# A change to a kernel

A Trainium2 kernel in raw Bass. Each change is traced through the code before it is run; then its result is given, and at the end why.

## The inputs

From the reference program:

~~~python
kernel_name = 'mk_adj_preln_d2_adj_r2_c76716'
_drawn_inputs = setup_inputs
def setup_inputs(seed: int=0):
    np.random.seed(seed)
    _w = jnp.asarray
    def _rec_inputs():
        import jax
        import jax.numpy as jnp
        _gk = jax.random.key(seed)
        x = -0.000929 + 1 * jax.random.normal(jax.random.fold_in(_gk, 1), (4096, 128), jnp.float32)
        _a = jax.random.bernoulli(jax.random.fold_in(_gk, 2), 0.00195312, (4096, 4096))
        _a = jnp.logical_or(_a, jnp.swapaxes(_a, -1, -2))
        _a = jnp.logical_or(_a, jnp.eye(4096, dtype=bool))
        adj = _a.astype(jnp.int32)
        return (x, adj)
    x, adj = _rec_inputs()
    def _L0_gnn_setup():
        import jax, jax.numpy as jnp
        import numpy as np
        from jax import lax
        N = 4096
        D = 128
        CHUNK = 128
        key = jax.random.key(seed)
        k1, k2 = jax.random.split(key)
        x = jax.random.normal(k1, (N, D), dtype=jnp.float32)
        adj = jax.random.randint(k2, (N, N), 0, 2, dtype=jnp.int32)
        return {'x': x, 'adj': adj}
    _L0_gnn_all = _L0_gnn_setup()
    _L0_gnn_in = {k: v for k, v in _L0_gnn_all.items() if k in ()}
    del _L0_gnn_all
    def _L1_gnn_setup():
        import jax, jax.numpy as jnp
        import numpy as np
        N = 4096
        D_IN = 128
        D_OUT = 128
        ALPHA = 0.2
        NEG = -9000000000000000.0
        key = jax.random.key(seed)
        k1, k2, k3, k4 = jax.random.split(key, 4)
        input = jax.random.normal(k1, (N, D_IN), dtype=jnp.float32)
        adj = jax.random.randint(k2, (N, N), 0, 2, dtype=jnp.int32)
        lim_w = 1.414 * np.sqrt(6.0 / (D_IN + D_OUT))
        W = jax.random.uniform(k3, (D_IN, D_OUT), jnp.float32, -lim_w, lim_w)
        lim_a = 1.414 * np.sqrt(6.0 / (2 * D_OUT + 1))
        a = jax.random.uniform(k4, (2 * D_OUT, 1), jnp.float32, -lim_a, lim_a)
        return {'input': input, 'adj': adj, 'W': W, 'a': a}
    _L1_gnn_all = _L1_gnn_setup()
    _L1_gnn_in = {k: v for k, v in _L1_gnn_all.items() if k in ('W', 'a')}
    del _L1_gnn_all
    return {'x': x, 'adj': adj, 'L1_gnn_W': _L1_gnn_in['W'], 'L1_gnn_a': _L1_gnn_in['a']}
def setup_inputs(seed=0):
    import zlib
    import numpy as np
    out = dict(_drawn_inputs(seed))
    spreads = {}
    factors = {}
    for name, (base, spread) in spreads.items():
        noise = np.random.default_rng([zlib.crc32(name.encode()), seed]).standard_normal(out[name].shape)
        drawn = base * np.exp(spread * noise) if base else spread * noise
        out[name] = jnp.asarray(drawn.astype(out[name].dtype))
    for name, factor in factors.items():
        out[name] = (out[name] * factor).astype(out[name].dtype)
    return out
~~~

## The kernel

This version passes the check below. Parts that the changes do not touch are left out, as marked.

~~~python
import math
import concourse.bass as bass
from concourse import mybir
from contextlib import ExitStack
F32, F16, I32 = mybir.dt.float32, mybir.dt.float16, mybir.dt.int32
ALU, ACT, AX = mybir.AluOpType, mybir.ActivationFunctionType, mybir.AxisListType
P = 128
N = 4096
D = 128
C = N // P
TI = 512
TILES = N // TI
ROWS = TI // P
PAIR = 2
STEPS = C // PAIR
UNIT = 4
UNITS = STEPS // UNIT
UCOLS = UNIT * PAIR * P
W = PAIR * TI
MARK = 1024.0
HSCALE = 4096.0
ONE_BITS = 15360.0
QUAD = 4
SUBSETS = 1 << QUAD
GROUPS = C // QUAD
WORDS = GROUPS * P
SLOTS = 8
FETCHES = 6
NG = 4
MID = 64.5
EPS = 1e-5
FAR = 2.0 ** 93
ALPHA = 0.2
TINY = 1e-18
STEEP_LOG = 32.0
STEEP = math.exp(STEEP_LOG)
def gnn_two_layers(nc, x, adj, w, a, out):
    ctx = ExitStack()
    with ctx:
        def sb(name, shape, dt, at=None):
            return (at or ctx).enter_context(nc.sbuf_tensor(name, shape, dt))
        ident_h = sb("ident_h", [P, P], F16)
        ident32 = sb("ident32", [P, P], F32)
        order_w = sb("order_w", [P, P], F16)
        x_rows = x.rearrange("(c p) d -> p c d", p=P)
        out_rows = out.rearrange("(c p) d -> p c d", p=P)
        edge_units = nc.dram_tensor("edge_units", (TILES * UNITS * P, UNIT * W), F16).ap()
        subset_max = nc.dram_tensor("subset_max", (SUBSETS * WORDS, D), F32).ap()
        w_in, x1_in = ctx.enter_context(nc.semaphore("w_in")), ctx.enter_context(nc.semaphore("x1_in"))
        w_sb = sb("w_sb", [P, D + 1], F32)
        a12 = sb("a12", [P, 2], F32)
        x1 = sb("x1", [P, C, D], F32)
        with ExitStack() as maxima:
            best = sb("best", [P, N], F32, maxima)
            left = sb("left", [P, C, D], F32, maxima)
            entry = sb("entry", [P, C, FETCHES], I32, maxima)
            found = sb("found", [P, NG, FETCHES, D], F32, maxima)
            with ExitStack() as layer0:
                h_hi = sb("h_hi", [P, C, D], F16, layer0)
                h_lo = sb("h_lo", [P, C, D], F16, layer0)
                bit_w = sb("bit_w", [P, QUAD, P], F16, layer0)
                word = sb("word", [P, GROUPS, P], F16, layer0)
                layers(nc, adj, x_rows, w, a, edge_units, subset_max, out_rows, w_sb, a12, w_in, x1, x1_in, h_hi, h_lo, ident_h, ident32, order_w, bit_w, word,
                       best, left, entry, found)
def wait_apart(eng, sem, value, passed):
    eng.wait_ge(sem, value)
    eng.sem_inc(passed, 1)
def layers(nc, adj, x_rows, w, a, edge_units, subset_max, out_rows, w_sb, a12, w_in, hs, x1_in, h_hi, h_lo, ident_h, ident32, order_w, bit_w, word,
           best, left, entry, found):
    ctx = ExitStack()
    with ctx:
        sb = lambda name, shape, dt: ctx.enter_context(nc.sbuf_tensor(name, shape, dt))
        ps = lambda name, shape, dt: ctx.enter_context(nc.psum_tensor(name, shape, dt))
        sem = lambda name: ctx.enter_context(nc.semaphore(name))
        PAIRS = TILES * STEPS
        LAG = 6
        RESTS = 6
        KEEP = 2
        KEPT = 3
        STAGES = 4
        LOADS = PAIRS // KEEP
        AHEAD = 4
        KCOLS = KEEP * PAIR * P
# ... lines 84 to 86 left out
        depth = sb("depth", [P, 4, W], F16)
        first = sb("first", [P, 4, W], F16)
        second = sb("second", [P, 4, W], F16)
        rest = sb("rest", [P, RESTS, W], F16)
        acc = sb("acc", [P, 2, W], F32)
        keys = sb("keys", [P, 2, ROWS, WORDS], F32)
# ... lines 93 to 101 left out
        flip_ps, flip_i, key_ps = late_ps[:, 0:TI].bitcast(F16), late_ps[:, 0:TI].bitcast(I32), late_ps[:, TI:W]
        HALF = C // 2
        EIGHTH = C // 8
        QUARTER = C // 4
# ... lines 106 to 108 left out
        diff_i, diff = lent[:, WORDS:WORDS + P].bitcast(I32), lent[:, WORDS + P:WORDS + 2 * P]
        x_stats = lent[:, WORDS + 2 * P:WORDS + 2 * P + 6 * C].rearrange("p (c s) -> p c s", s=6)
        x_mom = lent[:, WORDS + 4 * P:WORDS + 4 * P + 2 * C].rearrange("p (c s) -> p c s", s=2)
        x_std, x_rstd, x_eps = lent[:, WORDS + 5 * P:WORDS + 5 * P + C], lent[:, WORDS + 6 * P:WORDS + 6 * P + C], lent[:, WORDS + 7 * P:WORDS + 7 * P + 1]
        x_in = [sem(f"x_in{i}") for i in range(4)]
        iotas, x_var, x_root, x_step = sem("iotas"), sem("x_var"), sem("x_root"), sem("x_step")
        hs_ready, hi_ready, lo_ready = sem("hs_ready"), sem("hi_ready"), sem("lo_ready")
        lo_first = sem("lo_first")
        landed = [sem(f"landed{i}") for i in range(STAGES)]
        kept = [sem(f"kept{i}") for i in range(KEPT)]
        consts_made = sem("consts_made")
        flipped, edge_ready, ordered = sem("flipped"), sem("edge_ready"), sem("ordered")
        first_ready, depth_ready, second_ready, rest_ready = sem("first_ready"), sem("depth_ready"), sem("second_ready"), sem("rest_ready")
        picked, raised = sem("picked"), sem("raised")
        digested, keyed, folded = sem("digested"), sem("keyed"), sem("folded")
        topped, entry_ready, halved, reduced = sem("topped"), sem("entry_ready"), sem("halved"), sem("reduced")
        gathered = [[sem(f"gathered{i}_{k}") for k in range(2)] for i in range(NG)]
        chained, cleared = sem("subset_joined"), sem("subset_cleared")
        saved = [sem(f"saved{i}") for i in range(4)]
        saved_one = sem("saved_one")
        over_ready = sem("over_ready")
        again_go, again_in, again_sel, again_pick, again_max = (sem("again_" + e) for e in ("go", "in", "sel", "pick", "max"))
        apart_pe, apart_dve, apart_sp = (sem("apart_" + e) for e in ("pe", "dve", "sp"))
        anew_x, anew_rows, anew_mom, anew_std, anew_scaled, anew_h, anew_col, anew_moved, anew_step = (
            sem("anew_" + e) for e in ("x", "rows", "mom", "std", "scaled", "h", "col", "moved", "step"))
        CHAINS = ((3, 1, 2), (7, 3, 4), (15, 7, 8), (11, 3, 8), (5, 1, 4), (13, 5, 8), (6, 2, 4), (14, 6, 8), (9, 1, 8), (10, 2, 8), (12, 4, 8))
        SINGLES = {1: 0, 2: 1, 4: 2, 8: 3}
        subset_rows = subset_max.rearrange("(m p g) d -> m p g d", p=P, g=GROUPS)
        one_of = lambda b: hs.rearrange("p (g b) d -> p b g d", b=QUAD)[:, b, :, :]
        spare = lambda i: keys[:, 1, i, :].rearrange("p (g d) -> p g d", d=D)
        slot_of = {m: i % 4 for i, (m, _, _) in enumerate(CHAINS)}
        many_of = lambda m: one_of(SINGLES[m]) if m in SINGLES else spare(slot_of[m])
        GR = C // ROWS
        LAST = GR - 1
        PARTS = ((0, 1), (1, 2), (2, 4), (4, 6), (6, LAST), (LAST, GR))
        TRIO = 3
        ORDER = [(q, c) for lo, hi in ((0, 2),) + PARTS[2:] for q in range(TRIO) for c in range(lo * ROWS, hi * ROWS)]
        ORDER += [(q, c) for q in range(TRIO, TILES) for c in range(C)]
        PLACE = {at: n for n, at in enumerate(ORDER)}
        ENDS = [PLACE[q, C - 1] for q in range(TILES)]
        LOADED = list(dict.fromkeys(q * UNITS + c // (UNIT * PAIR) for q, c in ORDER))
        UNIT_AT = {m: k for k, m in enumerate(LOADED)}
        UNIT_END = [max(n for n, (q, c) in enumerate(ORDER) if q * UNITS + c // (UNIT * PAIR) == m) for m in LOADED]
        HALVED = (PAIRS - 1 - STEPS - 2 - LAG) // QUAD + 1
        EDGES = 4
        WEIGHTS = 6
        ALL = TILES * C
        PER = UNIT * PAIR
        x1, h, h_t = hs, left, best
# ... lines 158 to 166 left out
        def carve(cols):
            marks[0] += cols
            return room[:, marks[0] - cols:marks[0]]
# ... lines 170 to 178 left out
        APART = TI // 2
        THIRD = 136
# ... lines 181 to 215 left out
        with nc.Block() as block:
            @block.sync
            def _(sp):
                def load(n):
                    q, u = n // (STEPS // KEEP), n % (STEPS // KEEP)
                    sp.dma_start(stage[:, n % STAGES, :, :],
                                 adj[q * TI:(q + 1) * TI, u * KCOLS:(u + 1) * KCOLS].rearrange("(r p) j -> p r j", p=P)).then_inc(landed[n % STAGES], 16)
                def keep(n):
                    at, m = n % KEPT * KEEP, n * KEEP // UNIT
                    to = n * KEEP % UNIT * W
                    sp.wait_ge(edge_ready, (n + 1) * KEEP)
                    sp.dma_start(edge_units[m * P:(m + 1) * P, to:to + KEEP * W],
                                 edge_t[:, at:at + KEEP, :].rearrange("p s n -> p (s n)")).then_inc(kept[n % KEPT], 16)
                for i in range(4):
                    sp.dma_start(xs[:, i * QUARTER:(i + 1) * QUARTER, :], x_rows[:, i * QUARTER:(i + 1) * QUARTER, :]).then_inc(x_in[i], 16)
                for n in range(STAGES):
                    load(n)
                sp.dma_start(w_sb[:, 0:D], w).then_inc(w_in, 16)
                sp.dma_start(a12[:, 0:1], a[0:D, :]).then_inc(w_in, 16)
                sp.dma_start(a12[:, 1:2], a[D:2 * D, :]).then_inc(w_in, 16)
                for n in range(LOADS):
                    if n + STAGES < LOADS:
# ... lines 238 to 240 left out
                    if n == UNITS * 4:
                        sp.wait_ge(chained, len(CHAINS))
                        sp.wait_ge(saved_one, 64)
                        sp.dma_start(hs[:, :, :], x_rows).then_inc(x1_in, 16)
                for i in range(KEPT):
                    sp.wait_ge(kept[i], 16 * len(range(i, LOADS, KEPT)))
                for m in range(EDGES):
                    sp.wait_ge(flipped, (LOADS - STAGES + m + 1) * KEEP)
                    at = LOADED[m]
                    sp.dma_start(units[:, m, :], edge_units[at * P:(at + 1) * P, :]).then_inc(edge_in[m], 16)
                for m in range(EDGES, TILES * UNITS):
                    at = LOADED[m]
                    sp.wait_ge(made, UNIT_END[m - EDGES] + 1)
                    sp.dma_start(units[:, m % EDGES, :], edge_units[at * P:(at + 1) * P, :]).then_inc(edge_in[m % EDGES], 16)
                q = TILES - 1
                sp.wait_ge(last_done, 1)
                sp.dma_start(out_rows[:, q * ROWS:(q + 1) * ROWS, :], low[:, q % 2, :, :]).then_inc(last_stored, 16)
                sp.wait_ge(last_stored, 16)
                sp.wait_ge(stored[0], 16 * (TILES // 2))
# ... lines 260 to 262 left out
                with sp.If(redo > 0):
                    sp.dma_start(hs[:, :, :], x_rows).then_inc(anew_x, 16)
                    with sp.Fori(0, TILES) as q:
                        with sp.Fori(0, UNITS) as u:
                            with sp.Fori(0, UNIT * PAIR) as k:
                                wait_apart(sp, again_go, (q * UNITS + u) * (UNIT * PAIR) + k + 1, apart_sp)
                                sp.dma_start(edge_t[:, 0, 0:TI], edge_units[bass.ds((q * UNITS + u) * P, P), bass.ds(k * TI, TI)]).then_inc(again_in, 16)
                    with sp.Fori(0, C) as r:
                        wait_apart(sp, redo_go, r + 1, passed_sp)
                        sp.dma_start(rows_i, adj[bass.ds(r * P, P), :]).then_inc(redo_in, 16)
                        wait_apart(sp, redo_done, r + 1, passed_sp)
                        sp.dma_start(out_rows[:, bass.ds(r, 1), :], low[:, 0, 0:1, :]).then_inc(redo_out, 16)
                    sp.wait_ge(redo_out, 16 * C)
                sp.end_ifs()
            @block.gpsimd
            def _(pool):
# ... lines 279 to 281 left out
                for i in range(2, 8):
                    pool.wait_ge(hi_ready, i // 2 + 1)
                    part = slice(i * EIGHTH, (i + 1) * EIGHTH)
                    nc.gpsimd.tensor_tensor(h_lo[:, part, :], hs[:, part, :], h_hi[:, part, :], ALU.subtract).then_inc(lo_ready, 1)
                pool.wait_ge(hs_ready, 4)
                for m, b in SINGLES.items():
# ... lines 288 to 298 left out
                for n in range(C):
                    if n == LAST * ROWS - 2:
                        pool.wait_ge(folded, LAST)
                        pool.wait_ge(w_in, 48)
                        nc.gpsimd.tensor_scalar(a_wide[:, D:2 * D], ones[:, :], a12[:, 0:1], None, ALU.mult).then_inc(wide_made, 1)
                        nc.gpsimd.tensor_scalar(a_wide[:, 0:D], ones[:, :], a12[:, 1:2], None, ALU.mult).then_inc(wide_made, 1)
                    pool.wait_ge(entry_ready, n + 1)
                    if n >= NG:
                        pool.wait_ge(reduced, n - NG + 1)
                    for s in range(FETCHES):
                        if n < LAST * ROWS - 1:
                            pool.wait_ge(raised, 2 * (STEPS + 2 + QUAD * n) + 4 + s)
                        else:
                            b, t = (n, s - 2) if s >= 2 else (n - 1, FETCHES + s - 2)
# ... lines 313 to 315 left out
                def cut(q):
# ... lines 317 to 319 left out
                    al, ll = att[:, q % 2, :, :], low[:, q % 2, :, :]
                    nc.gpsimd.tensor_scalar(ll, al, 0.0, None, ALU.min).then_inc(low_made, 1)
                    nc.gpsimd.tensor_scalar(al, al, 0.0, -1.0, ALU.max, ALU.add).then_inc(kept_made, 1)
                    pool.wait_ge(kept_made, q + 1)
                    nc.gpsimd.tensor_tensor(al, al, x1[:, q * ROWS:(q + 1) * ROWS, :], ALU.add).then_inc(summed_up, 1)
                    pool.wait_ge(summed_up, q + 1)
                    pool.wait_ge(low_exp, q + 1)
                    nc.gpsimd.tensor_tensor(ll, ll, al, ALU.add).then_inc(finished, 1)
                    pool.wait_ge(finished, q + 1)
                    nc.gpsimd.dma_start(out_rows[:, q * ROWS:(q + 1) * ROWS, :], ll).then_inc(stored[q % 2], 16)
                for q in range(TILES - 1):
                    cut(q)
            @block.scalar
            def _(act):
                def edges(g):
                    act.wait_ge(flipped, g + 1)
                    n = g // KEEP
                    if g % KEEP == 0 and n >= KEPT:
                        act.wait_ge(kept[n % KEPT], 16 * (n // KEPT))
                    nc.scalar.activation(edge_t[:, g % (KEPT * KEEP), :].bitcast(I32), flip_i[:, :], ACT.Copy, scale=ONE_BITS).then_inc(edge_ready, 1)
                def select(g):
                    act.wait_ge(ordered, g + 1)
                    if g >= 4:
                        act.wait_ge(picked, 2 * g - 7)
                        act.wait_ge(second_ready, g // 2 - 1)
                        act.wait_ge(rest_ready, g // 2 - 1)
                    nc.scalar.activation(first[:, g % 4, :], order_ps[:, :], ACT.Relu, scale=-1.0, bias=1.0 - MARK).then_inc(first_ready, 1)
                    nc.scalar.activation(depth[:, g % 4, :], order_ps[:, :], ACT.Abs, bias=MARK - MID).then_inc(depth_ready, 1)
                def key(n):
                    q, g = n // GROUPS, n % GROUPS
                    if n == GROUPS:
                        for i in range(4):
                            act.wait_ge(saved[i], 48)
                    if g == 0 and q >= 2:
                        act.wait_ge(topped, ROWS * (q - 1))
                    act.wait_ge(digested, 2 * n + 2)
                    nc.scalar.activation(keys[:, q % 2, :, g * P:(g + 1) * P], key_ps[:, :].rearrange("p (r w) -> p r w", w=P), ACT.Copy).then_inc(keyed, 1)
                def spread(i):
                    half = slice(i * HALF, (i + 1) * HALF)
                    act.wait_ge(x_var, i + 1)
                    nc.scalar.activation(x_std[:, half], x_mom[:, half, 1], ACT.Sqrt, bias=x_eps).then_inc(x_root, 1)
                def high(i):
                    part = slice(i * QUARTER, (i + 1) * QUARTER)
                    act.wait_ge(hs_ready, i + 1)
                    nc.scalar.activation(h_hi[:, part, :], hs[:, part, :], ACT.Copy).then_inc(hi_ready, 1)
                def move(g):
                    act.wait_ge(col_put, g + 1)
                    nc.scalar.activation(group(h_t, g), col_ps(g)[:, :], ACT.Copy).then_inc(col_took, 1)
                def root(i):
                    lo, hi = PARTS[i]
                    act.wait_ge(mom_made, i + 1)
                    nc.scalar.activation(std[:, lo * ROWS:hi * ROWS], mom[:, lo * ROWS:hi * ROWS, 1], ACT.Sqrt, bias=eps[:, :]).then_inc(std_made, 1)
                def normalise(i):
                    lo, hi = PARTS[i]
                    act.wait_ge(scaled, i + 1)
                    for g in range(lo, hi):
                        for c in range(g * ROWS, (g + 1) * ROWS):
                            nc.scalar.activation(h[:, c, :], x1[:, c, :], ACT.Relu, scale=rstd[:, c:c + 1], bias=shift[:, c:c + 1]).then_inc(h_made, 1)
                        if g > lo:
                            move(g - 1)
# ... lines 380 to 388 left out
                select(1)
                edges(3)
                select(2)
                high(2)
                high(3)
                for g in range(PAIRS):
                    if g % 2 == 0 and g >= 4:
                        key(g // 2 - 2)
                    if g + 3 < PAIRS:
                        select(g + 3)
                    if g + AHEAD < PAIRS:
                        edges(g + AHEAD)
                    if g == PAIRS - 4:
                        act.wait_ge(small_put, 1)
                        nc.scalar.activation(w_t[:, :], wt_ps, ACT.Copy).then_inc(small_took, 1)
                    if g == PAIRS - 3:
                        act.wait_ge(small_put, 2)
                        nc.scalar.activation(w_sb[:, D:D + 1], wa_ps[:, 0:1], ACT.Copy).then_inc(small_took, 1)
                        nc.scalar.activation(wa[:, :], wa_ps, ACT.Copy).then_inc(small_took, 1)
                    if g == PAIRS - 2:
                        root(0)
                        normalise(0)
                key(PAIRS // 2 - 2)
                move(0)
                root(1)
                key(PAIRS // 2 - 1)
                def curve(g):
                    act.wait_ge(wh_put, g + 1)
                    nc.scalar.activation(slope[:, g * ROWS:(g + 1) * ROWS], t_of(g), ACT.Exp, scale=1.0 - ALPHA, bias=shifts[:, 0:1])
                    nc.scalar.activation(gain[:, g * ROWS:(g + 1) * ROWS], t_of(g), ACT.Exp, scale=ALPHA, bias=shifts[:, 1:2]).then_inc(curves, 1)
                    nc.scalar.activation(wh[:, g * ROWS:(g + 1) * ROWS, D], t_of(g), ACT.Exp, scale=ALPHA, bias=shifts[:, 1:2]).then_inc(wh_last, 1)
                def bound(q):
                    if q >= 4:
                        act.wait_ge(made, ENDS[q - 4] + 1)
                    act.wait_ge(source_put, q + 1)
                    nc.scalar.activation(limit[:, q % 4, :], source_ps(q)[:, :], ACT.Exp, scale=ALPHA - 1.0, bias=shifts[:, 0:1]).then_inc(limited, 1)
                def gather_wh(g):
                    act.wait_ge(curves, g + 1)
                    for c in range(g * ROWS, (g + 1) * ROWS):
                        nc.scalar.activation(wh[:, c, 0:D], wh_of(g, c % ROWS), ACT.Copy, scale=gain[:, c:c + 1]).then_inc(wh_made, 1)
                def norm(q):
                    act.wait_ge(rden_made, q + 1)
                    if q >= 2:
                        act.wait_ge(finished, q - 1)
                    for b in range(ROWS):
                        r = q * ROWS + b
                        nc.scalar.activation(att[:, q % 2, b, :], out_ps(q, b)[:, 0:D], ACT.Copy, scale=rden[:, r:r + 1]).then_inc(normed, 1)
                    if q == TILES - 1:
                        act.wait_ge(last_low, 1)
                    else:
                        act.wait_ge(low_made, q + 1)
                    nc.scalar.activation(low[:, q % 2, :, :], low[:, q % 2, :, :], ACT.Exp).then_inc(low_exp, 1)
# ... lines 441 to 469 left out
                with act.If(redo > 0):
                    act.wait_ge(anew_mom, 1)
                    nc.scalar.activation(std, mom[:, :, 1], ACT.Sqrt, bias=eps[:, :]).then_inc(anew_std, 1)
                    act.wait_ge(anew_scaled, 1)
                    for c in range(C):
                        nc.scalar.activation(h[:, c, :], x1[:, c, :], ACT.Relu, scale=rstd[:, c:c + 1], bias=shift[:, c:c + 1]).then_inc(anew_h, 1)
                    for g in range(GR):
                        act.wait_ge(anew_col, g + 1)
                        nc.scalar.activation(group(h_t, g), banks[g][:, :], ACT.Copy).then_inc(anew_moved, 1)
                    for g in range(GR):
                        act.wait_ge(redo_put, 10 + g)
                        nc.scalar.activation(wh[:, g * ROWS:(g + 1) * ROWS, 0:D], banks[g][:, :].rearrange("p (c d) -> p c d", d=D), ACT.Copy).then_inc(redo_wh, 1)
                    with act.Fori(0, C) as r:
                        wait_apart(act, redo_shift, r + 1, passed_act)
                        nc.scalar.activation(score, score, ACT.Exp, bias=top[:, 1:2]).then_inc(redo_exp, 1)
                        wait_apart(act, redo_low, r + 1, passed_act)
                        nc.scalar.activation(low[:, 0, 0, :], low[:, 0, 0, :], ACT.Exp).then_inc(redo_lexp, 1)
                act.end_ifs()
            @block.tensor
            def _(pe):
# ... lines 490 to 503 left out
                def rank(g):
                    pe.wait_ge(edge_ready, g + 1)
                    if g >= 1:
                        pe.wait_ge(depth_ready, g)
                    for c in range(PAIR):
                        last = nc.tensor.matmul(order_ps[:, c * TI:(c + 1) * TI], order_w[:, :], edge_t[:, g % (KEPT * KEEP), c * TI:(c + 1) * TI],
                                                start=True, stop=True)
                    last.then_inc(ordered, 1)
                def pick(g, k):
                    p = g % STEPS
                    if k == 0:
                        pe.wait_ge(first_ready, g + 1)
                        if g < STEPS // 4:
                            pe.wait_ge(lo_first, 1)
                        elif g < STEPS:
                            pe.wait_ge(lo_ready, g * PAIR // EIGHTH - 1)
                    else:
                        pe.wait_ge(second_ready, g // 2 + 1)
                    if g >= 1:
                        pe.wait_ge(raised, 2 * (g - 1) + k + 1)
                    s = first[:, g % 4, :] if k == 0 else second[:, g % 4, :]
                    for c in range(PAIR):
                        for part, half_h in enumerate((h_hi, h_lo)):
                            last = nc.tensor.matmul(pick_ps[k][:, c * TI:(c + 1) * TI], half_h[:, p * PAIR + c, :],
                                                    s[:, c * TI:(c + 1) * TI], start=part == 0, stop=part == 1)
                    last.then_inc(picked, 1)
                def digest(n, half):
                    if half == 0:
                        pe.wait_ge(rest_ready, n + 1)
                        if n >= 1:
                            pe.wait_ge(keyed, n)
                        nc.tensor.matmul(key_ps[:, :], ones_h[0:1, :], word[0:1, n % GROUPS:n % GROUPS + 1, :].broadcast_to((1, ROWS, P)), start=True, stop=False)
                    for r in range(half * ROWS // 2, (half + 1) * ROWS // 2):
                        for b in range(QUAD):
                            g, c = 2 * n + b // PAIR, b % PAIR
                            last = nc.tensor.matmul(key_ps[:, r * P:(r + 1) * P], rest[:, g % RESTS, c * TI + r * P:c * TI + (r + 1) * P],
                                                    bit_w[:, b, :], start=False, stop=r == ROWS - 1 and b == QUAD - 1)
                    last.then_inc(digested, 1)
                def rows(g):
                    if g == 0:
                        pe.wait_ge(depth_ready, PAIRS)
                        pe.wait_ge(folded, 2)
                    elif g == 2:
                        pe.wait_ge(folded, 4)
                        pe.wait_ge(raised, 2 * PAIRS - 1)
                    elif g == 4:
                        pe.wait_ge(col_took, 4)
                    elif g == 5:
                        pe.wait_ge(limited, 3)
                    elif g == 6:
                        pe.wait_ge(col_took, 5)
                    elif g == LAST:
                        pe.wait_ge(folded, TILES)
                        pe.wait_ge(joined, LAST)
                    for c in range(ROWS):
                        last = nc.tensor.transpose(row_ps(g)[:, c * P:(c + 1) * P], best[:, (g * ROWS + c) * P:(g * ROWS + c + 1) * P], ident32[:, :])
                    last.then_inc(rows_put, 1)
# ... lines 561 to 575 left out
                def sources(q):
                    if q == 0:
                        pe.wait_ge(raised, 2 * PAIRS)
                    elif q == 1:
                        pe.wait_ge(limited, 1)
# ... lines 581 to 589 left out
                def project(g):
# ... lines 591 to 594 left out
                    elif g == 1:
                        pe.wait_ge(keyed, PAIRS // 2)
                    else:
                        pe.wait_ge(wh_made, g * ROWS)
# ... lines 599 to 630 left out
                for g in range(PAIRS):
# ... lines 632 to 636 left out
                    if g == PAIRS - 4:
                        pe.wait_ge(edge_ready, PAIRS)
                        pe.wait_ge(w_in, 48)
                        nc.tensor.transpose(wt_ps, w_sb[:, 0:D], ident32[:, :]).then_inc(small_put, 1)
                    if g == PAIRS - 3:
                        pe.wait_ge(small_took, 1)
# ... lines 643 to 656 left out
                pe.wait_ge(t_top, 1)
                nc.tensor.transpose(turn_ps, peaks[:, 0:1], ident32[:, :]).then_inc(t_turned, 1)
                pe.wait_ge(t_all, 1)
                nc.tensor.matmul(spread_ps, ones[0:1, :], peaks[0:1, 1:2], start=True, stop=True).then_inc(t_spread, 1)
# ... lines 661 to 735 left out
            def _(dve):
                V = nc.vector
                def chain(i):
                    m, part, bit = CHAINS[i]
                    if i >= 4:
                        dve.wait_ge(saved[i % 4], 16 * (i // 4))
                    if i:
                        dve.wait_ge(chained, i)
                    V.tensor_tensor(spare(i % 4), many_of(part), one_of(SINGLES[bit]), ALU.max).then_inc(chained, 1)
                def seconds(m):
                    at = 2 * m % 4
                    dve.wait_ge(depth_ready, 2 * m + 2)
                    if m >= 2:
                        dve.wait_ge(picked, 4 * (m - 1))
                    V.tensor_scalar(second[:, at:at + 2, :], depth[:, at:at + 2, :], MID - 1, None, ALU.is_equal).then_inc(second_ready, 1)
                def rests(m):
                    at, to = 2 * m % 4, 2 * m % RESTS
                    if 2 * m >= RESTS:
                        dve.wait_ge(digested, 2 * (m - RESTS // 2 + 1))
                    V.tensor_scalar(rest[:, to:to + 2, :], depth[:, at:at + 2, :], MID - 1.5, None, ALU.is_lt).then_inc(rest_ready, 1)
                def take(g, k):
                    q, p = g // STEPS, g % STEPS
                    dve.wait_ge(picked, 2 * g + k + 1)
                    if p == 0 and k == 0:
                        if q >= 2:
                            dve.wait_ge(folded, q - 1)
                        V.tensor_scalar(acc[:, q % 2, :], pick_ps[k][:, :], 0.0, None, ALU.max).then_inc(raised, 1)
                    else:
                        dve.wait_ge(raised, 2 * g + k)
                        V.tensor_tensor(acc[:, q % 2, :], pick_ps[k][:, :], acc[:, q % 2, :], ALU.max).then_inc(raised, 1)
                def fold(q):
                    dve.wait_ge(raised, 2 * (q + 1) * STEPS)
                    V.tensor_tensor(best[:, q * TI:(q + 1) * TI], acc[:, q % 2, 0:TI], acc[:, q % 2, TI:W], ALU.max).then_inc(folded, 1)
                def search(n):
                    dve.wait_ge(keyed, (n // ROWS + 1) * GROUPS)
                    V.max(tops[:, n, :], keys[:, n // ROWS % 2, n % ROWS, :]).then_inc(topped, 1)
                def name(n):
                    dve.wait_ge(topped, n + 1)
                    V.tensor_copy(entry[:, n, :], tops[:, n, 0:FETCHES]).then_inc(entry_ready, 1)
                def halve(n, i):
                    low, high = ((0, 3), (3, 6)) if i == 0 else ((0, 1), (1, 2)) if i == 1 else ((0, 1), (2, 3))
                    if i == 0:
                        for k in range(2):
                            dve.wait_ge(gathered[n % NG][k], 16 * FETCHES // 2 * (n // NG + 1))
                    else:
                        dve.wait_ge(halved, 2 * n + i)
                    low, high = found[:, n % NG, low[0]:low[1], :], found[:, n % NG, high[0]:high[1], :]
                    if i < 2:
                        V.tensor_tensor(low, low, high, ALU.max).then_inc(halved, 1)
                    else:
                        V.tensor_tensor(left[:, n:n + 1, :], low, high, ALU.max).then_inc(reduced, 1)
                steps = [0]
                def follow(ins):
                    steps[0] += 1
                    ins.then_inc(x_step, 1)
                    dve.wait_ge(x_step, steps[0])
                def x_stat(i):
                    for k in range(2 * i, 2 * i + 2):
                        dve.wait_ge(x_in[k], 16)
                        for c in range(k * QUARTER, (k + 1) * QUARTER):
                            last = V.bn_stats(x_stats[:, c, :], xs[:, c, :])
                    follow(last)
                def x_moments(i):
                    for c in range(i * HALF, (i + 1) * HALF):
                        last = V.bn_aggr(x_mom[:, c, :], x_stats[:, c, :])
                    last.then_inc(x_var, 1)
                def x_scale(i):
# ... lines 803 to 810 left out
                    for k in range(2 * i, 2 * i + 2):
                        if k == 3:
                            dve.wait_ge(hi_ready, 1)
                            V.tensor_tensor(h_lo[:, 0:QUARTER, :], hs[:, 0:QUARTER, :], h_hi[:, 0:QUARTER, :], ALU.subtract).then_inc(lo_first, 1)
                        for c in range(k * QUARTER, (k + 1) * QUARTER):
                            last = V.tensor_scalar(hs[:, c, :], xs[:, c, :], x_mom[:, c, 0:1], x_rstd[:, c:c + 1], ALU.subtract, ALU.mult)
                        last.then_inc(hs_ready, 1)
                V.memset(x_eps, EPS)
                V.memset(eps[:, :], EPS)
                V.memset(ones[:, :], 1.0)
                V.memset(ones_h[:, :], 1.0)
                dve.wait_ge(iotas, 1)
                follow(V.tensor_copy(diff, diff_i))
                V.tensor_scalar(ident_h[:, :], diff, 0.0, None, ALU.is_equal)
                follow(V.tensor_scalar(ident32[:, :], diff, 0.0, -MARK, ALU.is_equal, ALU.mult))
                follow(V.scalar_tensor_tensor(out=order_w[:, :], in0=diff, scalar=0.0, in1=ident32[:, :], op0=ALU.is_gt, op1=ALU.add))
                V.tensor_scalar(ident32[:, :], diff, 0.0, None, ALU.is_equal)
                for b in range(QUAD):
                    V.tensor_scalar(bit_w[:, b, :], diff, 0.0, float(WORDS << b), ALU.is_equal, ALU.mult)
                dve.wait_ge(iotas, 2)
                V.tensor_copy(word[:, :, :], word_i).then_inc(consts_made, 1)
                x_stat(0)
                x_moments(0)
                x_stat(1)
                x_moments(1)
                for i in range(2):
                    x_scale(i)
                dve.wait_ge(hs_ready, 4)
                count = [0]
                def link(ins):
                    count[0] += 1
                    ins.then_inc(step, 1)
                    dve.wait_ge(step, count[0])
                def merge(g):
                    dve.wait_ge(rows_put, g + 1)
                    dve.wait_ge(reduced, (g + 1) * ROWS)
                    lg = left[:, g * ROWS:(g + 1) * ROWS, :].rearrange("p c d -> p (c d)")
                    V.tensor_tensor(lg, row_ps(g)[:, :], lg, ALU.max).then_inc(joined, 1)
                def add(g):
                    dve.wait_ge(joined, g + 1)
                    xg = x1[:, g * ROWS:(g + 1) * ROWS, :].rearrange("p c d -> p (c d)")
                    lg = left[:, g * ROWS:(g + 1) * ROWS, :].rearrange("p c d -> p (c d)")
                    V.scalar_tensor_tensor(out=xg, in0=lg, scalar=1.0 / HSCALE, in1=xg, op0=ALU.mult, op1=ALU.add).then_inc(x1_made, 1)
                def stat(g):
                    dve.wait_ge(x1_made, g + 1)
                    for c in range(g * ROWS, (g + 1) * ROWS):
                        last = V.bn_stats(stats[:, c, :], x1[:, c, :])
                    link(last)
                def moments(i):
                    lo, hi = PARTS[i]
                    for c in range(lo * ROWS, hi * ROWS):
                        last = V.bn_aggr(mom[:, c, :], stats[:, c, :])
                    link(last)
                    V.sem_inc(mom_made, 1)
                def scales(i):
                    lo, hi = PARTS[i]
                    cut = lambda t: t[:, lo * ROWS:hi * ROWS]
                    mean, spread = mom[:, lo * ROWS:hi * ROWS, 0], mom[:, lo * ROWS:hi * ROWS, 1]
                    V.tensor_scalar(cut(var), spread, EPS, None, ALU.add)
                    dve.wait_ge(std_made, i + 1)
                    link(V.reciprocal(cut(rstd), cut(std)))
                    link(V.tensor_tensor(cut(square), cut(rstd), cut(rstd), ALU.mult))
                    link(V.tensor_tensor(cut(square), cut(square), cut(var), ALU.mult))
                    link(V.tensor_scalar(cut(square), cut(square), -0.5, 1.5, ALU.mult, ALU.add))
                    link(V.tensor_tensor(cut(rstd), cut(rstd), cut(square), ALU.mult))
                    V.scalar_tensor_tensor(out=cut(shift), in0=mean, scalar=-1.0, in1=cut(rstd), op0=ALU.mult, op1=ALU.mult).then_inc(scaled, 1)
                seconds(0)
                for g in range(PAIRS):
                    q, p = g // STEPS, g % STEPS
                    take(g, 0)
                    if g % 2 == 0:
                        rests(g // 2)
                    elif g + 1 < PAIRS:
                        seconds(g // 2 + 1)
                    if g == PAIRS - 2:
                        scales(0)
                    if g == PAIRS - 1:
                        stat(1)
                        moments(1)
                    take(g, 1)
                    if g < len(CHAINS):
                        chain(g)
                    if p == 0 and q >= 1:
                        fold(q - 1)
                    n, i = (g - STEPS - 2) // QUAD, (g - STEPS - 2) % QUAD
# ... lines 896 to 902 left out
                    if g == PAIRS - 3:
                        dve.wait_ge(x1_in, 16)
                        merge(0)
                        add(0)
# ... lines 907 to 912 left out
                def cap(q):
                    dve.wait_ge(limited, q + 1)
                    V.tensor_scalar(limit[:, q % 4, :], limit[:, q % 4, :], STEEP, None, ALU.min).then_inc(capped, 1)
                    dve.wait_ge(capped, q + 1)
                def weigh(n):
                    q, c = ORDER[n]
                    m, k = UNIT_AT[q * UNITS + c // PER], c % PER
                    if k == 0:
                        dve.wait_ge(edge_in[m % EDGES], 16 * (m // EDGES + 1))
                    if n >= WEIGHTS:
                        dve.wait_ge(mixed, n - WEIGHTS + 1)
                    V.scalar_tensor_tensor(out=weight[:, n % WEIGHTS, :], in0=limit[:, q % 4, :], scalar=slope[:, c:c + 1],
                                           in1=units[:, m % EDGES, k * TI:(k + 1) * TI], op0=ALU.max, op1=ALU.mult).then_inc(made, 1)
                def sums(q):
                    dve.wait_ge(mixed, ENDS[max(q, TRIO - 1)] + 1)
                    for b in range(ROWS):
                        r = q * ROWS + b
                        V.tensor_copy(den[:, r:r + 1], out_ps(q, b)[:, D:D + 1]).then_inc(den_made, 1)
                def invert(q):
                    dve.wait_ge(den_made, (q + 1) * ROWS)
                    V.reciprocal(rden[:, q * ROWS:(q + 1) * ROWS], den[:, q * ROWS:(q + 1) * ROWS]).then_inc(rden_made, 1)
# ... lines 934 to 939 left out
                dve.wait_ge(t_spread, 1)
                V.tensor_scalar(shifts[:, 1:2], spread_ps, -ALPHA, None, ALU.mult).then_inc(shifted, 1)
                V.tensor_scalar(shifts[:, 0:1], spread_ps, ALPHA - 1.0, None, ALU.mult).then_inc(shifted, 1)
                search(C - 4)
                name(C - 4)
                def join(n):
                    for i in range(3):
                        halve(n, i)
                dve.wait_ge(digested, PAIRS)
                for n in range(ALL):
                    q, c = ORDER[n]
# ... lines 951 to 996 left out
                    if n == 60:
                        dve.wait_ge(entry_ready, C)
                        V.tensor_reduce(over[:, 0:1], tops[:, :, FETCHES], AX.X, ALU.max).then_inc(topped, 1)
                        dve.wait_ge(topped, C + 1)
                        V.tensor_scalar(over[:, 1:2], over[:, 0:1], float(WORDS), None, ALU.is_ge).then_inc(over_ready, 1)
                    if n == 62:
                        join(C - 2)
# ... lines 1004 to 1033 left out
                link(V.scalar_tensor_tensor(out=least[:, 2:3], in0=peaks[:, 2:3], scalar=STEEP, in1=over[:, 1:2], op0=ALU.is_gt, op1=ALU.add))
                V.scalar_tensor_tensor(out=least[:, 1:2], in0=least[:, 0:1], scalar=TINY, in1=least[:, 2:3], op0=ALU.is_lt, op1=ALU.add).then_inc(least_made, 1)
                dve.wait_ge(finished, TILES - 2)
                dve.wait_ge(stored[q % 2], 16 * (q // 2))
                dve.wait_ge(normed, C)
                V.tensor_scalar(ll, al, 0.0, None, ALU.min).then_inc(last_low, 1)
                V.tensor_scalar(al, al, 0.0, -1.0, ALU.max, ALU.add).then_inc(last_sum, 1)
                dve.wait_ge(last_sum, 1)
# ... lines 1042 to 1051 left out
                with dve.If(redo > 0):
# ... lines 1053 to 1103 left out
                    STEPS_R = 8
# ... lines 1105 to 1133 left out
def kernel(x, adj, L1_gnn_W, L1_gnn_a):
# ... lines 1135 to 1139 left out
    for name, arr in (("x", x), ("adj", adj), ("w", L1_gnn_W), ("a", L1_gnn_a)):
        arr = np.ascontiguousarray(arr)
        arrays[name] = arr
        args.append(nc.dram_tensor(name, arr.shape, mybir.dt.from_np(arr.dtype), kind="ExternalInput").ap())
    out = nc.dram_tensor("out", (N, D), F32, kind="ExternalOutput").ap()
# ... lines 1145 to 1148 left out
~~~

## The check

Each version is built for the chip and then run in the instruction-level simulator with its race detector on. The run must end, and the outputs must be finite and agree with the reference within bounds. A version can fail by a data race, a semaphore race, a deadlock, NaN or inf, wrong values, a read of memory that it has not written, or a refusal by the build. The simulator fills memory that was never written with NaN and refuses most reads of bytes that still belong to an earlier tile.

## Change 1, to the kernel above

~~~diff
--- before.py
+++ after.py
@@ -59,13 +59,14 @@
                 h_hi = sb("h_hi", [P, C, D], F16, layer0)
                 h_lo = sb("h_lo", [P, C, D], F16, layer0)
                 bit_w = sb("bit_w", [P, QUAD, P], F16, layer0)
+                half_w = sb("half_w", [P, QUAD, P], F16, layer0)
                 word = sb("word", [P, GROUPS, P], F16, layer0)
-                layers(nc, adj, x_rows, w, a, edge_units, subset_max, out_rows, w_sb, a12, w_in, x1, x1_in, h_hi, h_lo, ident_h, ident32, order_w, bit_w, word,
+                layers(nc, adj, x_rows, w, a, edge_units, subset_max, out_rows, w_sb, a12, w_in, x1, x1_in, h_hi, h_lo, ident_h, ident32, order_w, bit_w, half_w, word,
                        best, left, entry, found)
 def wait_apart(eng, sem, value, passed):
     eng.wait_ge(sem, value)
     eng.sem_inc(passed, 1)
-def layers(nc, adj, x_rows, w, a, edge_units, subset_max, out_rows, w_sb, a12, w_in, hs, x1_in, h_hi, h_lo, ident_h, ident32, order_w, bit_w, word,
+def layers(nc, adj, x_rows, w, a, edge_units, subset_max, out_rows, w_sb, a12, w_in, hs, x1_in, h_hi, h_lo, ident_h, ident32, order_w, bit_w, half_w, word,
            best, left, entry, found):
     ctx = ExitStack()
     with ctx:
@@ -118,7 +119,8 @@
         kept = [sem(f"kept{i}") for i in range(KEPT)]
         consts_made = sem("consts_made")
         flipped, edge_ready, ordered = sem("flipped"), sem("edge_ready"), sem("ordered")
-        first_ready, depth_ready, second_ready, rest_ready = sem("first_ready"), sem("depth_ready"), sem("second_ready"), sem("rest_ready")
+        first_ready, depth_ready, second_ready = sem("first_ready"), sem("depth_ready"), sem("second_ready")
+        rest_even, rest_odd = sem("rest_even"), sem("rest_odd")
         picked, raised = sem("picked"), sem("raised")
         digested, keyed, folded = sem("digested"), sem("keyed"), sem("folded")
         topped, entry_ready, halved, reduced = sem("topped"), sem("entry_ready"), sem("halved"), sem("reduced")
@@ -131,6 +133,11 @@
         apart_pe, apart_dve, apart_sp = (sem("apart_" + e) for e in ("pe", "dve", "sp"))
         anew_x, anew_rows, anew_mom, anew_std, anew_scaled, anew_h, anew_col, anew_moved, anew_step = (
             sem("anew_" + e) for e in ("x", "rows", "mom", "std", "scaled", "h", "col", "moved", "step"))
+        def rest_done(eng, m):
+            if m % 2 == 0:
+                eng.wait_ge(rest_even, m // 2 + 1)
+            else:
+                eng.wait_ge(rest_odd, 2 * (m // 2 + 1))
         CHAINS = ((3, 1, 2), (7, 3, 4), (15, 7, 8), (11, 3, 8), (5, 1, 4), (13, 5, 8), (6, 2, 4), (14, 6, 8), (9, 1, 8), (10, 2, 8), (12, 4, 8))
         SINGLES = {1: 0, 2: 1, 4: 2, 8: 3}
         subset_rows = subset_max.rearrange("(m p g) d -> m p g d", p=P, g=GROUPS)
@@ -342,9 +349,16 @@
                     if g >= 4:
                         act.wait_ge(picked, 2 * g - 7)
                         act.wait_ge(second_ready, g // 2 - 1)
-                        act.wait_ge(rest_ready, g // 2 - 1)
+                        rest_done(act, g // 2 - 2)
                     nc.scalar.activation(first[:, g % 4, :], order_ps[:, :], ACT.Relu, scale=-1.0, bias=1.0 - MARK).then_inc(first_ready, 1)
                     nc.scalar.activation(depth[:, g % 4, :], order_ps[:, :], ACT.Abs, bias=MARK - MID).then_inc(depth_ready, 1)
+                def later(g):
+                    m = g // 2
+                    to = g % RESTS
+                    act.wait_ge(depth_ready, g + 1)
+                    if 2 * m >= RESTS:
+                        act.wait_ge(digested, 2 * (m - RESTS // 2 + 1))
+                    nc.scalar.activation(rest[:, to, :], depth[:, g % 4, :], ACT.Sign, scale=-1.0, bias=MID - 1.5).then_inc(rest_odd, 1)
                 def key(n):
                     q, g = n // GROUPS, n % GROUPS
                     if n == GROUPS:
@@ -353,7 +367,8 @@
                     if g == 0 and q >= 2:
                         act.wait_ge(topped, ROWS * (q - 1))
                     act.wait_ge(digested, 2 * n + 2)
-                    nc.scalar.activation(keys[:, q % 2, :, g * P:(g + 1) * P], key_ps[:, :].rearrange("p (r w) -> p r w", w=P), ACT.Copy).then_inc(keyed, 1)
+                    nc.scalar.activation(keys[:, q % 2, :, g * P:(g + 1) * P], key_ps[:, :].rearrange("p (r w) -> p r w", w=P), ACT.Copy,
+                                         bias=(SUBSETS - 1) * WORDS / 2.0 if n % 2 else 0.0).then_inc(keyed, 1)
                 def spread(i):
                     half = slice(i * HALF, (i + 1) * HALF)
                     act.wait_ge(x_var, i + 1)
@@ -398,6 +413,8 @@
                         select(g + 3)
                     if g + AHEAD < PAIRS:
                         edges(g + AHEAD)
+                    if g // 2 % 2:
+                        later(g)
                     if g == PAIRS - 4:
                         act.wait_ge(small_put, 1)
                         nc.scalar.activation(w_t[:, :], wt_ps, ACT.Copy).then_inc(small_took, 1)
@@ -529,7 +546,7 @@
                     last.then_inc(picked, 1)
                 def digest(n, half):
                     if half == 0:
-                        pe.wait_ge(rest_ready, n + 1)
+                        rest_done(pe, n)
                         if n >= 1:
                             pe.wait_ge(keyed, n)
                         nc.tensor.matmul(key_ps[:, :], ones_h[0:1, :], word[0:1, n % GROUPS:n % GROUPS + 1, :].broadcast_to((1, ROWS, P)), start=True, stop=False)
@@ -537,7 +554,7 @@
                         for b in range(QUAD):
                             g, c = 2 * n + b // PAIR, b % PAIR
                             last = nc.tensor.matmul(key_ps[:, r * P:(r + 1) * P], rest[:, g % RESTS, c * TI + r * P:c * TI + (r + 1) * P],
-                                                    bit_w[:, b, :], start=False, stop=r == ROWS - 1 and b == QUAD - 1)
+                                                    (half_w if n % 2 else bit_w)[:, b, :], start=False, stop=r == ROWS - 1 and b == QUAD - 1)
                     last.then_inc(digested, 1)
                 def rows(g):
                     if g == 0:
@@ -752,7 +769,7 @@
                     at, to = 2 * m % 4, 2 * m % RESTS
                     if 2 * m >= RESTS:
                         dve.wait_ge(digested, 2 * (m - RESTS // 2 + 1))
-                    V.tensor_scalar(rest[:, to:to + 2, :], depth[:, at:at + 2, :], MID - 1.5, None, ALU.is_lt).then_inc(rest_ready, 1)
+                    V.tensor_scalar(rest[:, to:to + 2, :], depth[:, at:at + 2, :], MID - 1.5, None, ALU.is_lt).then_inc(rest_even, 1)
                 def take(g, k):
                     q, p = g // STEPS, g % STEPS
                     dve.wait_ge(picked, 2 * g + k + 1)
@@ -827,6 +844,7 @@
                 V.tensor_scalar(ident32[:, :], diff, 0.0, None, ALU.is_equal)
                 for b in range(QUAD):
                     V.tensor_scalar(bit_w[:, b, :], diff, 0.0, float(WORDS << b), ALU.is_equal, ALU.mult)
+                    V.tensor_scalar(half_w[:, b, :], diff, 0.0, (WORDS << b) / 2.0, ALU.is_equal, ALU.mult)
                 dve.wait_ge(iotas, 2)
                 V.tensor_copy(word[:, :, :], word_i).then_inc(consts_made, 1)
                 x_stat(0)
@@ -878,9 +896,9 @@
                 for g in range(PAIRS):
                     q, p = g // STEPS, g % STEPS
                     take(g, 0)
-                    if g % 2 == 0:
+                    if g % 4 == 0:
                         rests(g // 2)
-                    elif g + 1 < PAIRS:
+                    elif g % 2 and g + 1 < PAIRS:
                         seconds(g // 2 + 1)
                     if g == PAIRS - 2:
                         scales(0)
~~~

### Trace

1. The diff, hunk by hunk.
 - a. New SBUF tile `half_w`, [P, QUAD, P] F16, passed into `layers`.
 - b. `rest_ready` is replaced by `rest_even` and `rest_odd`; a helper `rest_done(eng, m)` chooses between them.
 - c. `select` replaces its `rest_ready` wait with `rest_done(act, g // 2 - 2)`; a new `later(g)` on the scalar engine writes one slot of `rest` from `depth` by `ACT.Sign`.
 - d. `key` adds a bias for odd `n`.
 - e. The scalar loop calls `later(g)` after `select(g + 3)` and `edges(g + AHEAD)`.
 - f. `digest` waits through `rest_done(pe, n)` and uses `half_w` for odd `n`.
 - g. `rests` increments `rest_even`; DVE writes `half_w`; the DVE loop calls `rests` only at `g % 4 == 0`.

2. Constants: C = 32, STEPS = 16, TILES = 8, PAIRS = 128, GROUPS = 8, WORDS = 1024, RESTS = 6, SUBSETS = 16, MID = 64.5.

3. `half_w` (a, g). It takes 4 × 128 × 2 = 1024 bytes per partition. The whole SBUF total cannot be formed from the printed lines. DVE writes it in the loop that fills `bit_w`, from `diff`, which `follow` has already waited for. It precedes `V.tensor_copy(word...).then_inc(consts_made, 1)` on DVE. Its first reader is `digest(1, 0)`, which waits for `rest_odd`; that increment follows `depth_ready`, then `ordered`, then `rank`, which needs `order_w`. Does that alone show `half_w` finished? A further link exists: PE's `pick` waits on `lo_first`, issued by DVE much later. ScalarE and VectorE queues are strict FIFO in the Trainium skill's PSUM page, but that page does not make a plain queue order a completion signal; PE's wait on `consts_made` would sit in left-out lines. This stays unresolved and does not decide the verdict.

4. Arithmetic (c, d, f). An edge gives order = -1024 + count, so depth = |count - 64.5|: 64.5, 63.5, 62.5 and so on. A missing edge gives at least 959.5. The old test was depth < 63. Can `Sign(63 - depth)` yield 0? Depths are never exactly 63, as edge depths are half-integers and the others exceed 900. So the result is +1 or -1. With `half_w` holding 512, 1024, 2048 and 4096, the sum is the word plus the old bits minus 7680. The bias is 15 × 1024 / 2 = 7680, so the key is restored exactly in fp32. Both `digest(n)` and `later` at m = n agree on parity. The values are correct. The ScalarE page gives `func(scale * in + bias)`, so the operand form has support there.

5. Counts of the new semaphores (b, g). DVE calls `rests` at g = 0, 4, 8, ..., 124, that is m = 0, 2, 4, ..., 62. `rest_even` reaches 1, 2, 3, ..., 32, and `rest_done` asks m // 2 + 1, which matches. `later(g)` runs when `g // 2 % 2` is 1: g = 2, 3, 6, 7, ..., 126, 127. Each m = 1, 3, 5, ... receives two increments. `rest_done` for m = 1 asks 2, for m = 3 asks 4, and for m = 63 asks 64. The totals agree, so no target is out of reach by count alone. `seconds` still runs at every odd g below 127.

6. Position of the waits on the scalar queue (c, e). Does `select` ask for an increment from a `later` placed behind it on the same engine? The printed loop order is `key`, `select(g + 3)`, `edges(g + AHEAD)`, `later(g)`. Before the loop, `select(1)` and `select(2)` are issued, so the loop starts with `select(3)`.
 - g = 0: `select(3)` has no guard, since 3 < 4. `later` is not called.
 - g = 1: `select(4)` calls `rest_done(act, 0)`, needing `rest_even` >= 1, which DVE gives at its g = 0. `later` is not called.
 - g = 2: `select(5)` asks again for m = 0. Then `later(2)` runs: it waits `depth_ready` >= 3, already issued by `select(2)`; no `digested` wait applies as 2 < 6. `rest_odd` becomes 1.
 - g = 3: `select(6)` calls `rest_done(act, 6 // 2 - 2)`, so m = 1. That is `eng.wait_ge(rest_odd, 2 * (1 // 2 + 1))`, which needs 2. `rest_odd` stands at 1.

7. Who could give the second increment? The only `then_inc(rest_odd, 1)` is in `later`. The only call of `later` in the diff is the loop's, and unchanged left-out lines cannot call a name that did not exist before. The next call, `later(3)`, is placed after `select(6)` in iteration g = 3. The wait is on the scalar engine's own stream, and the architecture page gives each engine one instruction stream with its own program counter. `later(3)` therefore cannot be reached until `select(6)` passes, which requires `later(3)`.

8. Could the wait pass some other way? The old code waited for `rest_ready`, incremented by DVE at its g = 2, which is independent of the scalar stream. The new DVE loop has no `rests(1)`: g = 2 fails both `g % 4 == 0` and `g % 2`. Nothing else increments `rest_odd`. The cycle is closed, on every schedule.

9. A middle trip shows the same pattern: at g = 7, `select(10)` has m = 3 and needs 4, while only `later(2)`, `later(3)` and `later(6)` precede it, giving 3. At g = 6, `select(9)` has m = 2 and is met by `rest_even`. The last affected trip is g = 123, where `select(126)` needs m = 61 ahead of `later(123)`.

10. Consequences on other engines. PE runs out of `ordered` work when `depth` for step 6 never arrives. `digest(1, 0)` also waits for `rest_odd` >= 2, so `key(1)` never gets its `digested` value. DVE's `take` then waits on `picked`. All engines come to rest.

11. Remaining places, briefly. `later` reads `depth[:, g % 4, :]` after `depth_ready` >= g + 1, and slot g % 4 is, where g + 4 < PAIRS, next rewritten by `select(g + 4)`, issued one iteration later. `rest` slots of m - 3 and m are separated by the `digested` wait of 2(m - 2), which covers both halves of digest m - 3.

12. Weighing. The arithmetic and the counts hold. The `half_w` ordering and the total space are left open here, and neither gives a certain failure. The scalar engine waiting in `select(6)` for its own later `later(3)` is certain and met at g = 3 of the first tile. The forecast is a deadlock.

Verdict before the run: it deadlocks (chance of passing: 3 in 100).

### Result

The version deadlocked.

~~~text
DeadlockException: Deadlock detected!
simulate(): machine quiescent with 10 timeline(s) still parked — deadlock:
  Core 0: ACT waits for an instruction of its own.
  The program has branches, so an instruction said to be still to come may never run.
  Core 0: ACT is stuck at I-1491 (Activation, kernel.py:353): rest_odd (Sem129) is 1 and must be >= 2. ACT I-1496 (Activation, kernel.py:361) would add 1, but comes 3 instructions after this wait, on the same engine; 62 more instructions would add to it.
  Core 0: PL is stuck at I-502 (DMACopy, kernel.py:298): subset_joined (Sem147) is 4 and must be >= 5. DVE I-9682 (TensorTensor, kernel.py:761) would add 1, but comes 3 instructions after I-9678, where DVE is stuck; 6 more instructions would add to it.
  Core 0: DVE is stuck at I-9678 (EventSemaphore, just before kernel.py:782): picked (Sem130) is 9 and must be >= 10. PE I-3370 (Matmult, kernel.py:544) would add 1, but comes 16 instructions after I-3352, where PE is stuck; 246 more instructions would add to it.
  Core 0: PE is stuck at I-3352 (EventSemaphore, just before kernel.py:526): edge_ready (Sem123) is 7 and must be >= 8. ACT I-1494 (Activation, kernel.
~~~

## Trying a fix

Step 6 found this fault: ACT is stuck in `select(6)` with `rest_odd` at 1 and 2 needed, and I-1496, three instructions behind, is `later(3)`. The repair issues `later(g)` before `select(g + 3)`; one move in the loop mends every trip of step 9.

~~~diff
--- before.py
+++ after.py
@@ -410,10 +410,10 @@
                     if g % 2 == 0 and g >= 4:
                         key(g // 2 - 2)
+                    if g // 2 % 2:
+                        later(g)
                     if g + 3 < PAIRS:
                         select(g + 3)
                     if g + AHEAD < PAIRS:
                         edges(g + AHEAD)
-                    if g // 2 % 2:
-                        later(g)
                     if g == PAIRS - 4:
                         act.wait_ge(small_put, 1)
~~~

`later(g)` needs `depth_ready` from `select(g)`, three trips earlier, and a `digested` count that `key(g // 2 - 2)` has already waited for, so it closes no new cycle. At g = 3 `rest_odd` reaches 2 before `select(6)`, and the same holds at g = 7 and 123. Tile sizes and counts stay the same. The remaining risk is a race that the deadlock hid, over `half_w` or memory reused in left-out lines; it weighs little. Chance of passing: 85 in 100.

The patched version passed the check.

The run confirms that moving `later(g)` up cures the cycle; the patched version was not run on a chip. The count in `rest_done` still guards both reads of `depth`. Given up is the placing of `later(g)` behind `select(g + 3)` and `edges(g + AHEAD)`. In the forecast, "from `select(g)`, three trips earlier" is false for g = 2, since `select(2)` is issued before the loop. No other printed place needs mending.

## Why change 1 failed

An engine cannot pass a wait whose count needs an increment placed behind it in its own stream; the Trainium skill's page "Trainium Architecture — The Big Picture" gives each engine one instruction stream. Before the change `select` also waited for a whole pair of reads, but DVE did them, so that wait needed no increment placed behind it in ACT's own stream, and `rest_ready` still kept the `depth` slot from being overwritten too early. A chip would hang too (not run).

The trace in hindsight. The forecast was right, and steps 6 to 8 decided it. Step 10 is false in "PE runs out of `ordered` work when `depth` for step 6 never arrives": PE stands in `rank(7)` at its `edge_ready` wait, because `edges(7)` is placed after `select(6)` on ACT; that wait comes before the `depth_ready` one, and PE had not reached `digest(1, 0)`. Step 8 is false in calling the old increment at DVE's g = 2 "independent of the scalar stream": `seconds(1)`, ahead of it on DVE, waits for `depth_ready` 4, which `select(3)` gives. That `select(3)` stands before `select(6)`, so the old order closed no cycle there. Step 3 left the `half_w` order and the space total open; the patched version keeps `half_w`, so the build accepts the space and the simulator the order, which does not settle that order on a chip.

To carry over. When work moves from one engine to another whose own stream already waits for it, check each such wait's target against the increments issued earlier in that stream, and place the moved work before the first wait that counts it.
